# A change to a kernel

A Trainium2 kernel in Tile for eight cores. Each change is traced through the code before it is run; then its result is given, and at the end why.

## The inputs

From the reference program:

~~~python
kernel_name = 'mk_vit_tower_d1_tok_img2048_r4_e84625'
_drawn_inputs = setup_float32
def setup_float32(seed: int=0):
    np.random.seed(seed)
    _w = jnp.asarray
    def _rec_inputs():
        import jax
        import jax.numpy as jnp
        _rk = jax.random.key(0)
        x = -0.00178296 + 0.498989 * jax.random.normal(jax.random.fold_in(_rk, 1), (32, 256, 64, 2), jnp.float32)
        return x
    x = _rec_inputs()
    def _L0_tok_setup():
        import jax, jax.numpy as jnp
        import numpy as np
        H, N, CCH, LLEN = (256, 64, 1, 512)
        key = jax.random.key(0)
        k1, k2 = jax.random.split(key, 2)
        log_dt = jax.random.uniform(k1, (H,), jnp.float32, float(np.log(0.001)), float(np.log(0.1)))
        C = 0.5 * jax.random.normal(k2, (CCH, H, N, 2), jnp.float32)
        log_w_real = jnp.full((H, N), float(np.log(0.5)), jnp.float32)
        w_imag = jnp.broadcast_to(np.pi * jnp.arange(N, dtype=jnp.float32), (H, N)) + jnp.zeros((H, N), jnp.float32)
        return {'C': C, 'log_dt': log_dt, 'log_w_real': log_w_real, 'w_imag': w_imag, 'L': LLEN}
    _L0_tok_all = _L0_tok_setup()
    _L0_tok_in = {k: v for k, v in _L0_tok_all.items() if k in ('log_dt', 'log_w_real', 'w_imag')}
    del _L0_tok_all
    def _L0_attn_setup():
        import jax, jax.numpy as jnp
        import numpy as np
        key = jax.random.key(0)
        B, C, N = (8, 64, 512)
        x = jax.random.normal(key, (B, C, N), dtype=jnp.float32)
        return {'x': x}
    _L0_attn_all = _L0_attn_setup()
    _L0_attn_in = {k: v for k, v in _L0_attn_all.items() if k in ()}
    del _L0_attn_all
    def _L0_ffn_setup():
        import jax, jax.numpy as jnp
        import numpy as np
        B, S, D, E, FF, TOPK = (4, 512, 512, 8, 128, 2)
        key = jax.random.key(0)
        k0, k1, k2, k3, k4 = jax.random.split(key, 5)
        x = jax.random.normal(k0, (B, S, D), dtype=jnp.float32)
        router_w = jax.random.normal(k1, (E, D), dtype=jnp.float32) * 0.02
        w1 = jax.random.normal(k2, (E, D, FF), dtype=jnp.float32) * 0.02
        w2 = jax.random.normal(k3, (E, FF, D), dtype=jnp.float32) * 0.02
        w3 = jax.random.normal(k4, (E, D, FF), dtype=jnp.float32) * 0.02
        return {'x': x, 'router_w': router_w, 'w1': w1, 'w2': w2, 'w3': w3}
    _L0_ffn_all = _L0_ffn_setup()
    _L0_ffn_in = {k: v for k, v in _L0_ffn_all.items() if k in ('router_w', 'w1', 'w2', 'w3')}
    del _L0_ffn_all
    return {'x': x, 'L0_tok_log_dt': _L0_tok_in['log_dt'], 'L0_tok_log_w_real': _L0_tok_in['log_w_real'], 'L0_tok_w_imag': _L0_tok_in['w_imag'], 'L0_ffn_router_w': _L0_ffn_in['router_w'], 'L0_ffn_w1': _L0_ffn_in['w1'], 'L0_ffn_w2': _L0_ffn_in['w2'], 'L0_ffn_w3': _L0_ffn_in['w3']}
def setup_float32(seed=0):
    import zlib
    import numpy as np
    out = dict(_drawn_inputs(seed))
    spreads = {'L0_tok_log_w_real': (-0.6931471824645996, 0.2)}
    factors = {'L0_ffn_router_w': 3.686, 'L0_ffn_w1': 3.312, 'L0_ffn_w2': 3.242, 'L0_ffn_w3': 3.251}
    for name, (base, spread) in spreads.items():
        noise = np.random.default_rng([zlib.crc32(name.encode()), seed]).standard_normal(out[name].shape)
        drawn = base * np.exp(spread * noise) if base else spread * noise
        out[name] = jnp.asarray(drawn.astype(out[name].dtype))
    for name, factor in factors.items():
        out[name] = (out[name] * factor).astype(out[name].dtype)
    return out
def setup_inputs():
    return {k: jnp.asarray(v).astype(jnp.bfloat16) for k, v in setup_float32(0).items()}
~~~

## The kernel

This version passes the check below.

~~~python
import math
from contextlib import ExitStack
import numpy as np
import ml_dtypes
from concourse import mybir
from concourse.kernels.custom_comms.operand import get_peer_info
from concourse.libnrt import ArmIdentity
F32 = mybir.dt.float32
F16 = mybir.dt.float16
BF = mybir.dt.bfloat16
OP = mybir.AluOpType
AF = mybir.ActivationFunctionType
AX = mybir.AxisListType
G8 = [list(range(8))]
M8 = ("core_a", "core_b", "hbm")
HS = 64.0
SD = 2048.0
MAGIC = 12582912.0
TW = 2.0 * math.pi * (1 - 2e-5)
EPS = 1e-5
def input_shard_spec():
    return {
        "x": (None, M8, None, None),
        "L0_tok_log_dt": (M8,),
        "L0_tok_log_w_real": (M8, None),
        "L0_tok_w_imag": (M8, None),
    }
def _consts():
    c = np.zeros((128, 40), np.float32)
    c[:, 0:4] = (1, 128, 256, 384)
    c[:, 4:20] = np.arange(16)
    c[:, 20:28] = 16 * np.arange(8)
    off1 = np.where(np.arange(128) < 64, 0.25, 0.0)
    off2 = np.where(np.arange(128) < 64, 0.5, 0.25)
    c[:, 28] = off1
    c[:, 29] = off2
    c[:, 30] = TW * off1
    c[:, 31] = TW * off2
    c[:, 32] = TW * 0.25
    c[:, 33] = np.where(np.arange(128) < 64, 1.0, -1.0)
    c[:, 34:36] = -0.5
    return c
def _peer(arm, r):
    want = arm.logical - arm.logical % 8 + r
    for k in range(8):
        b = ArmIdentity(int(arm) - int(arm) % 8 + k, n=128)
        if b.logical == want:
            return b
    raise ValueError(r)
def kernel(tc, ins, outs):
    nc = tc.nc
    V, S, T, P = nc.vector, nc.scalar, nc.tensor, nc.gpsimd
    out = outs[0]
    x = ins["x"]
    cst_d = nc.inline_tensor(_consts(), name="cst_tab")
    idb_d = nc.inline_tensor(np.eye(128).astype(ml_dtypes.bfloat16), name="idb_tab")
    idh_d = nc.inline_tensor(np.eye(128).astype(np.float16), name="idh_tab")
    pid = nc.sync.partition_id()
    with (
        tc.sbuf_pool(name="const", bufs=1) as cp,
        tc.sbuf_pool(name="at", bufs=2) as ap,
        tc.psum_pool(name="ps", bufs=1) as pp,
        ExitStack() as stack,
    ):
        def bank(name):
            return pp.tile([128, 512], F32, name=name, tag="bank", bufs=8)
        def tp(name, dt=F16):
            return pp.tile([128, 1024], dt, name=name, tag="bank", bufs=8)
        cst = cp.tile([128, 40], F32, name="cst")
        idb = cp.tile([128, 128], BF, name="idb")
        idh = cp.tile([128, 128], F16, name="idh")
        recvg = [cp.tile([128, 8, 32, 2, 4], F16, name=f"recv{g}") for g in range(2)]
        recv = [recvg[b // 2][:, :, :, b % 2, :] for b in range(4)]
        w13 = cp.tile([128, 2, 8, 4, 128], BF, name="w13")
        w2 = cp.tile([128, 8, 512], BF, name="w2")
        rwn = cp.tile([8, 512], BF, name="rwn")
        rwT = cp.tile([128, 4, 8], F16, name="rwT")
        with tc.sbuf_pool(name="s1", bufs=1) as sp:
            ldb = sp.tile([128, 32], BF, name="ldb")
            lw2 = sp.tile([32, 2, 64], BF, name="lw2")
            wi2 = sp.tile([32, 2, 64], BF, name="wi2")
            xb = sp.tile([128, 8, 64, 2], BF, name="xb")
            dum = sp.tile([128, 2], F32, name="dum")
            V.memset(dum[:], 0.0)
            S.activation(dum[:, 0:1], dum[:, 1:2], AF.Exp)
            nc.sync.dma_start(out=lw2[:], in_=ins["L0_tok_log_w_real"][:, :].unsqueeze(1).to_broadcast([32, 2, 64]))
            nc.scalar.dma_start(out=idb[:], in_=idb_d[:, :])
            nc.sync.dma_start(out=wi2[:], in_=ins["L0_tok_w_imag"][:, :].unsqueeze(1).to_broadcast([32, 2, 64]))
            nc.scalar.dma_start(out=ldb[:], in_=ins["L0_tok_log_dt"][:].unsqueeze(0).to_broadcast([128, 32]))
            nc.sync.dma_start(out=cst[:], in_=cst_d[:, :])
            xr = x.rearrange("(s b) (q h) n r -> b q s (h n r)", b=4, q=4)
            for b in range(4):
                (nc.sync if b % 2 else nc.scalar).dma_start(
                    out=xb[32 * b : 32 * b + 32, :, :, :].rearrange("p h n r -> p (h n r)"),
                    in_=xr[b],
                )
            nc.sync.dma_start(out=idh[:], in_=idh_d[:, :])
            nc.sync.dma_start(out=rwn[:], in_=ins["L0_ffn_router_w"][:, :])
            for m, k in enumerate(("L0_ffn_w1", "L0_ffn_w3")):
                nc.sync.dma_start(
                    out=w13[:, m, :, :, :].rearrange("p e c f -> p e (c f)"),
                    in_=ins[k].rearrange("e (p c) f -> p e (c f)", c=4),
                )
            nc.sync.dma_start(out=w2[:], in_=ins["L0_ffn_w2"].rearrange("e f d -> f e d"))
            pt = tp("pt", BF)
            T.transpose(pt[:, 0:32], lw2[:].rearrange("h a n -> h (a n)"), idb[0:32, 0:32])
            T.transpose(pt[:, 32:64], wi2[:].rearrange("h a n -> h (a n)"), idb[0:32, 0:32])
            dt = sp.tile([128, 32], F32, name="dt")
            ww = sp.tile([128, 2, 32], F32, name="ww")
            wr, wi = ww[:, 0, :], ww[:, 1, :]
            S.activation(wr, pt[:, 0:32], AF.Exp)
            S.activation(dt[:], ldb[:], AF.Exp)
            V.tensor_copy(wi, pt[:, 32:64])
            ph = sp.tile([128, 32], F32, name="ph")
            tmp = sp.tile([128, 32], F32, name="tmp")
            na = sp.tile([128, 32], F32, name="na")
            ts = sp.tile([128, 2, 32, 4], F32, name="ts")
            es = sp.tile([128, 32, 4], F32, name="es")
            t = sp.tile([128, 32, 24], F32, name="t")
            ee = sp.tile([128, 32, 24], F32, name="ee")
            dn = sp.tile([128, 32], F32, name="dn")
            t2 = sp.tile([128, 32], F32, name="t2")
            kk = sp.tile([128, 32], F32, name="kk")
            lsm = cst[:, 0:4].unsqueeze(1).to_broadcast([128, 32, 4])
            lbg = cst[:, 4:28].unsqueeze(1).to_broadcast([128, 32, 24])
            V.scalar_tensor_tensor(na[:], wr, -1.0, dt[:], OP.mult, OP.mult)
            V.scalar_tensor_tensor(ph[:], wi, 1.0 / (2 * math.pi), dt[:], OP.mult, OP.mult)
            P.tensor_tensor(es[:], na[:].unsqueeze(2).to_broadcast([128, 32, 4]), lsm, OP.mult)
            P.tensor_tensor(ee[:], na[:].unsqueeze(2).to_broadcast([128, 32, 24]), lbg, OP.mult)
            V.tensor_scalar(tmp[:], ph[:], MAGIC, MAGIC, OP.add, OP.subtract)
            V.tensor_tensor(ph[:], ph[:], tmp[:], OP.subtract)
            S.activation(es[:], es[:], AF.Exp)
            last_exp = S.activation(ee[:], ee[:], AF.Exp)
            V.tensor_tensor(ts[:, 1, :, :], ph[:].unsqueeze(2).to_broadcast([128, 32, 4]), lsm, OP.mult)
            V.tensor_scalar(ts[:, 0, :, :], ts[:, 1, :, :], 0.25, None, OP.add)
            ys = sp.tile([128, 2, 32, 4], F32, name="ys")
            V.tensor_scalar(ys[:], ts[:], MAGIC, None, OP.add)
            V.scalar_tensor_tensor(ys[:], ys[:], MAGIC, ts[:], OP.subtract, OP.subtract)
            sin0 = S.activation(ys[:], ys[:], AF.Sin, scale=-TW)
            tc.add_manual_dep(
                sin0.ins, last_exp.ins.name,
                mybir.DependencyInfo(mybir.DependencyClass.NoSync, mybir.DependencyReason.DATA),
                reason="one table set at a time",
            )
            V.tensor_tensor(t[:], ph[:].unsqueeze(2).to_broadcast([128, 32, 24]), lbg, OP.mult)
            P.tensor_tensor(dn[:], wr, wr, OP.mult)
            P.tensor_tensor(t2[:], wi, wi, OP.mult)
            P.tensor_tensor(dn[:], dn[:], t2[:], OP.add)
            def trig(name, lo, hi, off, bias):
                n = hi - lo
                y = sp.tile([128, 32, n], F32, name="y_" + name)
                if off is None:
                    V.tensor_scalar(y[:], t[:, :, lo:hi], MAGIC, None, OP.add)
                else:
                    V.tensor_scalar(y[:], t[:, :, lo:hi], off, MAGIC, OP.add, OP.add)
                V.scalar_tensor_tensor(y[:], y[:], MAGIC, t[:, :, lo:hi], OP.subtract, OP.subtract)
                if bias is None:
                    i = S.activation(y[:], y[:], AF.Sin, scale=-TW)
                else:
                    i = S.activation(y[:], y[:], AF.Sin, scale=-TW, bias=bias)
                tc.add_manual_dep(
                    i.ins, sin0.ins.name,
                    mybir.DependencyInfo(mybir.DependencyClass.NoSync, mybir.DependencyReason.DATA),
                    reason="small angles first",
                )
                return y
            V.reciprocal(kk[:], dn[:])
            V.tensor_scalar(kk[:], kk[:], -2.0 * SD, None, OP.mult)
            rb = trig("rb", 0, 16, 0.25, cst[:, 32:33])
            q1 = trig("t1", 16, 24, cst[:, 28:29], cst[:, 30:31])
            rz = sp.tile([128, 2, 32, 4], F32, name="rz")
            a1 = sp.tile([128, 32], F32, name="a1")
            p1 = sp.tile([128, 2, 32], F32, name="p1")
            p2 = sp.tile([128, 2, 32], F32, name="p2")
            gg = sp.tile([128, 2, 32, 4], F32, name="gg")
            s1 = sp.tile([128, 2, 32, 3], F32, name="s1")
            s2 = sp.tile([128, 2, 32, 3], F32, name="s2")
            V.tensor_tensor(rz[:], ys[:], es[:].unsqueeze(1).to_broadcast([128, 2, 32, 4]), OP.mult)
            V.tensor_scalar(a1[:], rz[:, 0, :, 0], -1.0, None, OP.add)
            V.tensor_tensor(p1[:], ww[:], a1[:].unsqueeze(1).to_broadcast([128, 2, 32]), OP.mult)
            V.tensor_tensor(p2[:], ww[:], rz[:, 1:2, :, 0].to_broadcast([128, 2, 32]), OP.mult)
            V.tensor_tensor(p1[:, 0, :], p1[:, 0, :], p2[:, 1, :], OP.subtract)
            V.tensor_tensor(p1[:, 1, :], p1[:, 1, :], p2[:, 0, :], OP.add)
            V.tensor_tensor(gg[:, :, :, 0], p1[:], kk[:].unsqueeze(1).to_broadcast([128, 2, 32]), OP.mult)
            V.tensor_tensor(s1[:], rz[:, :, :, 1:4], gg[:, 0:1, :, 0:1].to_broadcast([128, 2, 32, 3]), OP.mult)
            V.tensor_tensor(s2[:], rz[:, :, :, 1:4], gg[:, 1:2, :, 0:1].to_broadcast([128, 2, 32, 3]), OP.mult)
            V.tensor_tensor(gg[:, 0, :, 1:4], s1[:, 0, :, :], s2[:, 1, :, :], OP.subtract)
            V.tensor_tensor(gg[:, 1, :, 1:4], s1[:, 1, :, :], s2[:, 0, :, :], OP.add)
            ca = sp.tile([128, 32, 4, 2], F16, name="ca")
            cb = sp.tile([128, 32, 4, 2], F16, name="cb")
            S.activation(ca[:], gg[:, 0, :, :].unsqueeze(3).to_broadcast([128, 32, 4, 2]), AF.Identity, scale=cst[:, 33:34])
            V.tensor_scalar(cb[:], gg[:, 1, :, :].unsqueeze(3).to_broadcast([128, 32, 4, 2]), -1.0, None, OP.mult)
            ib = trig("ib", 0, 16, None, None)
            q2 = trig("t2", 16, 24, cst[:, 29:30], cst[:, 31:32])
            rbh = sp.tile([128, 32, 16], F16, name="rbh")
            ibh = sp.tile([128, 32, 16], F16, name="ibh")
            t1d = sp.tile([128, 32, 8, 2], F16, name="t1d")
            t2d = sp.tile([128, 32, 8, 2], F16, name="t2d")
            eb, ea = ee[:, :, 0:16], ee[:, :, 16:24]
            V.tensor_tensor(rbh[:], rb[:], eb, OP.mult)
            V.tensor_tensor(
                t1d[:], q1[:].unsqueeze(3).to_broadcast([128, 32, 8, 2]), ea.unsqueeze(3).to_broadcast([128, 32, 8, 2]), OP.mult
            )
            V.tensor_tensor(ibh[:], ib[:], eb, OP.mult)
            V.tensor_tensor(
                t2d[:], q2[:].unsqueeze(3).to_broadcast([128, 32, 8, 2]), ea.unsqueeze(3).to_broadcast([128, 32, 8, 2]), OP.mult
            )
            xt = sp.tile([128, 4, 32, 8], BF, name="xt")
            xs = sp.tile([128, 4, 32, 8], BF, name="xs")
            for r, dst in ((0, xt), (1, xs)):
                px = tp("px", BF)
                for h in range(8):
                    for q in range(2):
                        T.transpose(px[64 * q : 64 * q + 64, 128 * h : 128 * h + 128], xb[:, h, :, q ^ r], idb[:])
                S.activation(
                    dst[:].rearrange("p b (q h) s -> p h b q s", q=4),
                    px[:].rearrange("p (h b q s) -> p h b q s", h=8, b=4, q=4),
                    AF.Copy,
                )
            v1 = sp.tile([128, 32, 128], F16, name="v1")
            v2 = sp.tile([128, 32, 128], F16, name="v2")
            d1 = sp.tile([128, 4, 32, 32], F16, name="d1")
            d2 = sp.tile([128, 4, 32, 32], F16, name="d2")
            def vprod(k):
                hs = slice(8 * k, 8 * k + 8)
                for dst, td, bb in ((v1, t1d, rbh), (v2, t2d, ibh)):
                    V.tensor_tensor(
                        dst[:, hs, :].rearrange("p h (a b t) -> p h a b t", a=8, t=2),
                        td[:, hs, :, :].unsqueeze(3).to_broadcast([128, 8, 8, 8, 2]),
                        bb[:, hs, :].rearrange("p h (b t) -> p h b t", t=2).unsqueeze(2).to_broadcast([128, 8, 8, 8, 2]),
                        OP.mult,
                    )
            def dprod(eng, dst, src, co, b):
                eng.tensor_tensor(
                    dst[:, b, :, :].rearrange("p h (a s t) -> p h a s t", a=4, t=2),
                    src[:, b, :, :].rearrange("p h (s t) -> p h s t", t=2).unsqueeze(2).to_broadcast([128, 32, 4, 4, 2]),
                    co[:].unsqueeze(3).to_broadcast([128, 32, 4, 4, 2]),
                    OP.mult,
                )
            for b in range(2):
                dprod(V, d1, xt, ca, b)
                dprod(V, d2, xs, cb, b)
            for b in range(2, 4):
                dprod(P, d1, xt, ca, b)
                dprod(P, d2, xs, cb, b)
            for k in range(4):
                vprod(k)
            rt = tp("rt", BF)
            for c in range(4):
                T.transpose(rt[:, c * 8 : c * 8 + 8], rwn[:].rearrange("e (p c) -> e c p", c=4)[:, c, :], idb[0:8, 0:8])
            S.activation(rwT[:].rearrange("p a b -> p (a b)"), rt[:, 0:32], AF.Copy)
            snd = [sp.tile([128, 8, 32, 2, 4], F16, name=f"snd{g}") for g in range(2)]
            with tc.collective(replica_groups=G8, shared_outs=[r[:] for r in recvg], sems=2) as cc:
                for g in range(2):
                    for k in range(4):
                        hp = bank("hp")
                        for j in range(8):
                            h = 8 * k + j
                            o = hp[:, 64 * j : 64 * j + 64]
                            for i, (vt, dd) in enumerate(((v1, d1), (v1, d2), (v2, d1), (v2, d2))):
                                T.matmul(o, vt[:, h, :], dd[:, 2 * g : 2 * g + 2, h, :], start=(i == 0), stop=(i == 3))
                        S.activation(
                            snd[g][:, :, 8 * k : 8 * k + 8, :, :].rearrange("p s h b a -> p (h b a) s"),
                            hp[:].rearrange("p (f s) -> p f s", s=8),
                            AF.Copy, scale=HS / SD,
                        )
                    n = cc.remote_dma_broadcast_einops(
                        recvg[g][:].rearrange("p r h b a -> p r (h b a)"),
                        snd[g][:].rearrange("p s h b a -> p s (h b a)"),
                        remote_sem=cc.sems[g], rearrange="R p S f -> S p R f",
                    )
                    cc.wait_inc(cc.sems[g], n, acquire=[recvg[g][:]])
        x2T = ap.tile([128, 4, 4, 256], F16, name="x2T", bufs=1)
        fp = stack.enter_context(tc.sbuf_pool(name="ff", bufs=2))
        rsd = fp.tile([128, 4, 2, 512], F16, name="rsd", bufs=1)
        me2 = ap.tile([128, 4, 2], F32, name="me2", bufs=1)
        yo = fp.tile([128, 4, 2, 512], BF, name="yo", bufs=1)
        idh2 = idh[:].unsqueeze(1).to_broadcast([128, 2, 128])
        gbs = {}
        def attention(b):
            def hT(a, c):
                return recv[b][:, 4 * c : 4 * c + 4, :, a].rearrange("p r h -> p (r h)")
            hn = tp("hn")
            for c in range(2):
                for a in range(4):
                    T.transpose(hn[:, c * 512 + a * 128 : c * 512 + a * 128 + 128], hT(a, c), idh[:])
            st = ap.tile([128, 2, 6], F32, name="st", bufs=4)
            mv = ap.tile([128, 2, 2], F32, name="mv", bufs=4)
            ve = ap.tile([128, 2], F32, name="ve", bufs=4)
            sg = ap.tile([128, 2], F32, name="sg", bufs=4)
            rs = ap.tile([128, 2], F32, name="rs", bufs=4)
            nm = ap.tile([128, 2], F32, name="nm", bufs=4)
            for c in range(2):
                V.bn_stats(st[:, c, :], hn[:, c * 512 : c * 512 + 512])
                V.bn_aggr(mv[:, c, :], st[:, c, :])
            V.tensor_scalar(ve[:], mv[:, :, 1], EPS * HS * HS, None, OP.add)
            P.tensor_tensor(rs[:], ve[:], cst[:, 34:36], OP.pow)
            V.tensor_scalar(sg[:], ve[:], 1.0 / HS, None, OP.mult)
            V.scalar_tensor_tensor(nm[:], mv[:, :, 0], -1.0, rs[:], OP.mult, OP.mult)
            nn = ap.tile([128, 2, 512], F16, name="nn", bufs=4)
            for c in range(2):
                S.activation(nn[:, c, :], hn[:, c * 512 : c * 512 + 512], AF.Identity, bias=nm[:, c : c + 1], scale=rs[:, c : c + 1])
            dgs = ap.tile([128, 2, 128], F16, name="dgs", bufs=4)
            P.tensor_tensor(dgs[:], idh2, sg[:].unsqueeze(2).to_broadcast([128, 2, 128]), OP.mult)
            yield
            pe = ap.tile([128, 4, 512], F16, name="pe", bufs=3)
            mx = ap.tile([128, 4], F32, name="mx", bufs=4)
            den = ap.tile([128, 4], F32, name="den", bufs=4)
            dgr = ap.tile([128, 4, 128], F16, name="dgr", bufs=4)
            for i in range(4):
                s = bank("s")
                for c in range(2):
                    T.matmul(s[:], nn[:, c, i * 128 : i * 128 + 128], nn[:, c, :], start=(c == 0), stop=(c == 1))
                V.tensor_reduce(mx[:, i : i + 1], s[:], AX.X, OP.max, negate=True)
                S.activation(pe[:, i, :], s[:], AF.Exp, bias=mx[:, i : i + 1], accum_out=den[:, i : i + 1])
                if i % 2:
                    sl = slice(i - 1, i + 1)
                    V.reciprocal(den[:, sl], den[:, sl])
                    P.tensor_tensor(dgr[:, sl, :], idh2, den[:, sl].unsqueeze(2).to_broadcast([128, 2, 128]), OP.mult)
            yield
            pT = ap.tile([128, 4, 512], F16, name="pT", bufs=2)
            for j in range(4):
                pt = bank("ptp")
                for i in range(4):
                    T.matmul(pt[:, i * 128 : i * 128 + 128], pe[:, i, j * 128 : j * 128 + 128], dgr[:, i, :], start=True, stop=True)
                S.activation(pT[:, j, :], pt[:], AF.Copy)
            yield
            uu = [bank("uu") for _ in range(2)]
            st2 = ap.tile([128, 2, 6], F32, name="st2", bufs=4)
            mv2 = ap.tile([128, 2, 2], F32, name="mv2", bufs=4)
            tv = ap.tile([128, 2], F32, name="tv", bufs=4)
            rr = ap.tile([128, 2], F32, name="rr", bufs=4)
            nm2 = ap.tile([128, 2], F32, name="nm2", bufs=4)
            sd2 = ap.tile([128, 2], F32, name="sd2", bufs=4)
            c2 = ap.tile([128, 2], F32, name="c2", bufs=4)
            x2 = ap.tile([128, 2, 512], F16, name="x2", bufs=3)
            for c in range(2):
                T.matmul(uu[c][:], dgs[:, c, :], nn[:, c, :], start=True, stop=False)
                for j in range(4):
                    T.matmul(uu[c][:], hT(j, c), pT[:, j, :], start=False, stop=(j == 3))
                V.bn_stats(st2[:, c, :], uu[c][:])
                V.bn_aggr(mv2[:, c, :], st2[:, c, :])
            V.scalar_tensor_tensor(tv[:], ve[:], EPS, mv2[:, :, 1], OP.mult, OP.add)
            P.tensor_tensor(rr[:], tv[:], cst[:, 34:36], OP.pow)
            V.scalar_tensor_tensor(nm2[:], mv2[:, :, 0], -1.0, rr[:], OP.mult, OP.mult)
            for c in range(2):
                S.activation(x2[:, c, :], uu[c][:], AF.Identity, bias=nm2[:, c : c + 1], scale=rr[:, c : c + 1])
            P.tensor_tensor(sd2[:], tv[:], rr[:], OP.mult)
            P.tensor_tensor(sd2[:], sd2[:], rs[:], OP.mult)
            sdx = ap.tile([128, 2], F32, name="sdx", bufs=4)
            P.tensor_copy(sdx[:], sd2[:])
            V.scalar_tensor_tensor(c2[:], mv[:, :, 0], 1.0 / HS, nm[:], OP.mult, OP.add)
            P.tensor_tensor(sd2[:], mv2[:, :, 0], rs[:], OP.mult)
            P.tensor_tensor(me2[:, b, :], sd2[:], c2[:], OP.add)
            for c in range(2):
                P.tensor_scalar(rsd[:, b, c, :], x2[:, c, :], sdx[:, c : c + 1], me2[:, b, c : c + 1], OP.mult, OP.add)
            yield
            xp = tp("xp")
            for d in range(4):
                for c in range(2):
                    T.transpose(
                        xp[:, d * 256 + c * 128 : d * 256 + c * 128 + 128],
                        x2[:, c, :].rearrange("p (l d) -> p d l", d=4)[:, d, :], idh[:],
                    )
            V.tensor_copy(x2T[:, b, :, :].rearrange("p a b -> p (a b)"), xp[:])
            yield
            gb = fp.tile([128, 8, 2, 128], F16, name="gb", bufs=3)
            gbs[b] = gb
            m8 = ap.tile([128, 2, 8], F32, name="m8", bufs=4)
            nm1 = ap.tile([128, 2], F32, name="nm1", bufs=4)
            e8 = ap.tile([128, 2, 8], F32, name="e8", bufs=4)
            g8 = ap.tile([128, 2, 8], F32, name="g8", bufs=4)
            gs = ap.tile([128, 2], F32, name="gs", bufs=4)
            g16 = ap.tile([128, 2, 8], F16, name="g16", bufs=4)
            sc8 = ap.tile([128, 2, 8], F32, name="sc8", bufs=4)
            rp = pp.tile([128, 2, 8], F32, name="rp", tag="bank", bufs=8)
            for c in range(2):
                for d in range(4):
                    T.matmul(rp[:, c, :], x2T[:, b, d, c * 128 : c * 128 + 128], rwT[:, d, :], start=(d == 0), stop=(d == 3))
            V.tensor_copy(sc8[:], rp[:])
            for c in range(2):
                V.max(m8[:, c, :], sc8[:, c, :])
            V.tensor_scalar(nm1[:], m8[:, :, 0], -1.0, None, OP.mult)
            for c in range(2):
                S.activation(e8[:, c, :], sc8[:, c, :], AF.Exp, bias=nm1[:, c : c + 1])
                V.scalar_tensor_tensor(g8[:, c, :], sc8[:, c, :], m8[:, c, 1:2], e8[:, c, :], OP.is_ge, OP.mult, accum_out=gs[:, c : c + 1])
            V.reciprocal(gs[:], gs[:])
            V.scalar_tensor_tensor(g16[:], g8[:], 0.5, gs[:].unsqueeze(2).to_broadcast([128, 2, 8]), OP.mult, OP.mult)
            yield
            gp = tp("gp")
            for c in range(2):
                T.transpose(gp[0:8, c * 128 : c * 128 + 128], g16[:, c, :], idh[:])
            gT = ap.tile([8, 256], F16, name="gT", bufs=4)
            V.tensor_copy(gT[:], gp[0:8, 0:256])
            gd = tc.dram_tile([8, 256], F16, name=f"gd{b}")
            nc.sync.dma_start(out=gd[:, :], in_=gT[:])
            nc.sync.dma_start(
                out=gb[:].rearrange("p e c t -> p (e c t)"),
                in_=gd.rearrange("e t -> (e t)").unsqueeze(0).to_broadcast([128, 2048]),
            )
            yield
        def ffn(b, c0, c1):
            gb = gbs[b]
            nt = 128 * (c1 - c0)
            tk = slice(128 * c0, 128 * c1)
            hm = fp.tile([128, 8, 256], F16, name="hm")
            for e2 in range(4):
                th = fp.tile([128, 2, 256], F32, name="th")
                u = fp.tile([128, 2, 256], F16, name="u")
                ug = fp.tile([128, 2, 256], F16, name="ug")
                es = slice(2 * e2, 2 * e2 + 2)
                xx = [bank("xx") for _ in range(2)]
                for m in range(2):
                    for k in range(2):
                        for d in range(4):
                            T.matmul(xx[m][:, k * nt : k * nt + nt], w13[:, m, 2 * e2 + k, d, :], x2T[:, b, d, tk], start=(d == 0), stop=(d == 3))
                x1 = xx[0][:, 0 : 2 * nt].rearrange("p (e t) -> p e t", e=2)
                x3 = xx[1][:, 0 : 2 * nt].rearrange("p (e t) -> p e t", e=2)
                S.activation(th[:, :, 0:nt], x1, AF.Tanh, scale=0.5)
                V.scalar_tensor_tensor(u[:, :, 0:nt], th[:, :, 0:nt], 1.0, x1, OP.add, OP.mult)
                V.tensor_tensor(ug[:, :, 0:nt], x3, u[:, :, 0:nt], OP.mult)
                P.tensor_tensor(hm[:, es, 0:nt], ug[:, :, 0:nt], gb[:, es, c0:c1, :].rearrange("p e c t -> p e (c t)"), OP.mult)
                yield
            for c in range(c0, c1):
                yy = bank("yy")
                for e in range(8):
                    T.matmul(yy[:], hm[:, e, (c - c0) * 128 : (c - c0) * 128 + 128], w2[:, e, :], start=(e == 0), stop=(e == 7))
                V.tensor_tensor(yo[:, b, c, :], yy[:], rsd[:, b, c, :], OP.add)
                yield
        o = out.rearrange("(r b) (t p) f -> p b t r f", r=8, p=128)
        def send(cc, k, b, c0, c1):
            for arm in tc.SwitchCoreId([mybir.EngineType.Pool], n=128):
                me = arm.logical % 8
                if me:
                    dst = _peer(arm, 0)
                    cc.remote_dma(
                        every[:, b, me - 1, c0:c1, :].rearrange("p c f -> p (c f)"),
                        yo[:, b, c0:c1, :].rearrange("p c f -> p (c f)"),
                        remote_sem=cc.sems[k], pid=dst.pa.pnc, routing_id=dst.pa.rid,
                        dma_engine_mask=get_peer_info(arm.pa, dst.pa).peer_dma_mask,
                    )
                else:
                    if k == 0:
                        cc.wait_entry_barrier(synchronizes=[every[:]])
                    n = sum(bin(get_peer_info(_peer(arm, r).pa, arm.pa).peer_dma_mask).count("1") for r in range(1, 8))
                    cc.wait_inc(cc.sems[k], n, acquire=[every[:, b, :, c0:c1, :]])
        def store(b, c0, c1):
            with tc.If(pid == 0):
                for c in range(c0, c1):
                    nc.sync.dma_start(out=o[:, b, c, 0, :], in_=yo[:, b, c, :])
                    nc.sync.dma_start(out=o[:, b, c, 1:8, :], in_=every[:, b, :, c, :])
        at = [attention(b) for b in range(4)]
        ff = [ffn(0, 0, 2), ffn(1, 0, 2), ffn(2, 0, 2), ffn(3, 0, 1), ffn(3, 1, 2)]
        if True:
            every = fp.tile([128, 4, 7, 2, 512], BF, name="every", bufs=1)
            with tc.collective(replica_groups=G8, shared_outs=[every[:]], sems=5) as cc:
                def run(order):
                    for w in order.split():
                        next((ff if w[0] == "f" else at)[int(w[1])], None)
                run("h0 s0 h1 h2 h3 p0 s1 u0 s2 p1 s3 x0 u1 r0 p2 p3 u2 g0 x1 u3 r1 f0 x2 f0 g1 r2 x3 f0 r3 f0 g2 f1 g3 f1 f0 f0 f1 f1")
                send(cc, 0, 0, 0, 2)
                run("f2 f2 f1 f1")
                send(cc, 1, 1, 0, 2)
                run("f2 f2 f3 f3")
                store(0, 0, 2)
                run("f2 f2")
                send(cc, 2, 2, 0, 2)
                store(1, 0, 2)
                run("f3 f3 f4 f4 f3")
                store(2, 0, 2)
                send(cc, 3, 3, 0, 1)
                run("f4 f4 f4")
                store(3, 0, 1)
                send(cc, 4, 3, 1, 2)
                store(3, 1, 2)
~~~

## The check

Each version is built for the chip and then run in the instruction-level simulator with its race detector on. The run must end, and the outputs must be finite and agree with the reference within bounds. A version can fail by a data race, a semaphore race, a deadlock, NaN or inf, wrong values, a read of memory that it has not written, or a refusal by the build. The simulator fills memory that was never written with NaN and refuses most reads of bytes that still belong to an earlier tile. Tile gives a tile its slot at its first write; tiles of one tag take their slots in the order in which the code first writes them, while other ready work may be reordered; a deadlock over slots is found when the kernel is built.

## Change 1, to the kernel above

~~~diff
--- before.py
+++ after.py
@@ -102,6 +102,12 @@
                     in_=ins[k].rearrange("e (p c) f -> p e (c f)", c=4),
                 )
             nc.sync.dma_start(out=w2[:], in_=ins["L0_ffn_w2"].rearrange("e f d -> f e d"))
+            def after(a, b, why):
+                tc.add_manual_dep(
+                    a.ins, b.ins.name,
+                    mybir.DependencyInfo(mybir.DependencyClass.NoSync, mybir.DependencyReason.DATA),
+                    reason=why,
+                )
             pt = tp("pt", BF)
             T.transpose(pt[:, 0:32], lw2[:].rearrange("h a n -> h (a n)"), idb[0:32, 0:32])
             T.transpose(pt[:, 32:64], wi2[:].rearrange("h a n -> h (a n)"), idb[0:32, 0:32])
@@ -137,15 +143,12 @@
             V.tensor_scalar(ys[:], ts[:], MAGIC, None, OP.add)
             V.scalar_tensor_tensor(ys[:], ys[:], MAGIC, ts[:], OP.subtract, OP.subtract)
             sin0 = S.activation(ys[:], ys[:], AF.Sin, scale=-TW)
-            tc.add_manual_dep(
-                sin0.ins, last_exp.ins.name,
-                mybir.DependencyInfo(mybir.DependencyClass.NoSync, mybir.DependencyReason.DATA),
-                reason="one table set at a time",
-            )
+            after(sin0, last_exp, "one table set at a time")
             V.tensor_tensor(t[:], ph[:].unsqueeze(2).to_broadcast([128, 32, 24]), lbg, OP.mult)
             P.tensor_tensor(dn[:], wr, wr, OP.mult)
             P.tensor_tensor(t2[:], wi, wi, OP.mult)
             P.tensor_tensor(dn[:], dn[:], t2[:], OP.add)
+            sins = []
             def trig(name, lo, hi, off, bias):
                 n = hi - lo
                 y = sp.tile([128, 32, n], F32, name="y_" + name)
@@ -158,11 +161,8 @@
                     i = S.activation(y[:], y[:], AF.Sin, scale=-TW)
                 else:
                     i = S.activation(y[:], y[:], AF.Sin, scale=-TW, bias=bias)
-                tc.add_manual_dep(
-                    i.ins, sin0.ins.name,
-                    mybir.DependencyInfo(mybir.DependencyClass.NoSync, mybir.DependencyReason.DATA),
-                    reason="small angles first",
-                )
+                after(i, sin0, "small angles first")
+                sins.append(i)
                 return y
             V.reciprocal(kk[:], dn[:])
             V.tensor_scalar(kk[:], kk[:], -2.0 * SD, None, OP.mult)
@@ -198,11 +198,11 @@
             t2d = sp.tile([128, 32, 8, 2], F16, name="t2d")
             eb, ea = ee[:, :, 0:16], ee[:, :, 16:24]
             V.tensor_tensor(rbh[:], rb[:], eb, OP.mult)
-            V.tensor_tensor(
+            P.tensor_tensor(
                 t1d[:], q1[:].unsqueeze(3).to_broadcast([128, 32, 8, 2]), ea.unsqueeze(3).to_broadcast([128, 32, 8, 2]), OP.mult
             )
             V.tensor_tensor(ibh[:], ib[:], eb, OP.mult)
-            V.tensor_tensor(
+            P.tensor_tensor(
                 t2d[:], q2[:].unsqueeze(3).to_broadcast([128, 32, 8, 2]), ea.unsqueeze(3).to_broadcast([128, 32, 8, 2]), OP.mult
             )
             xt = sp.tile([128, 4, 32, 8], BF, name="xt")
@@ -212,11 +212,12 @@
                 for h in range(8):
                     for q in range(2):
                         T.transpose(px[64 * q : 64 * q + 64, 128 * h : 128 * h + 128], xb[:, h, :, q ^ r], idb[:])
-                S.activation(
+                xc = S.activation(
                     dst[:].rearrange("p b (q h) s -> p h b q s", q=4),
                     px[:].rearrange("p (h b q s) -> p h b q s", h=8, b=4, q=4),
                     AF.Copy,
                 )
+                after(xc, last_exp, "exponentials first")
             v1 = sp.tile([128, 32, 128], F16, name="v1")
             v2 = sp.tile([128, 32, 128], F16, name="v2")
             d1 = sp.tile([128, 4, 32, 32], F16, name="d1")
@@ -245,6 +246,9 @@
                 dprod(P, d2, xs, cb, b)
             for k in range(4):
                 vprod(k)
+            warm = S.activation(dum[:, 0:1], dum[:, 1:2], AF.Exp)
+            for i in sins:
+                after(warm, i, "table set of the attention")
             rt = tp("rt", BF)
             for c in range(4):
                 T.transpose(rt[:, c * 8 : c * 8 + 8], rwn[:].rearrange("e (p c) -> e c p", c=4)[:, c, :], idb[0:8, 0:8])
@@ -365,7 +369,6 @@
             V.tensor_copy(x2T[:, b, :, :].rearrange("p a b -> p (a b)"), xp[:])
             yield
             gb = fp.tile([128, 8, 2, 128], F16, name="gb", bufs=3)
-            gbs[b] = gb
             m8 = ap.tile([128, 2, 8], F32, name="m8", bufs=4)
             nm1 = ap.tile([128, 2], F32, name="nm1", bufs=4)
             e8 = ap.tile([128, 2, 8], F32, name="e8", bufs=4)
@@ -398,16 +401,22 @@
                 out=gb[:].rearrange("p e c t -> p (e c t)"),
                 in_=gd.rearrange("e t -> (e t)").unsqueeze(0).to_broadcast([128, 2048]),
             )
+            gbs[b] = gb
             yield
         def ffn(b, c0, c1):
-            gb = gbs[b]
+            todo = []
+            def gates():
+                while b in gbs and todo:
+                    es, ug = todo.pop(0)
+                    g = gbs[b][:, es, c0:c1, :].rearrange("p e c t -> p e (c t)")
+                    P.tensor_tensor(hm[:, es, 0:nt], ug[:, :, 0:nt], g, OP.mult)
             nt = 128 * (c1 - c0)
             tk = slice(128 * c0, 128 * c1)
             hm = fp.tile([128, 8, 256], F16, name="hm")
             for e2 in range(4):
                 th = fp.tile([128, 2, 256], F32, name="th")
                 u = fp.tile([128, 2, 256], F16, name="u")
-                ug = fp.tile([128, 2, 256], F16, name="ug")
+                ug = fp.tile([128, 2, 256], F16, name="ug", bufs=4)
                 es = slice(2 * e2, 2 * e2 + 2)
                 xx = [bank("xx") for _ in range(2)]
                 for m in range(2):
@@ -419,8 +428,10 @@
                 S.activation(th[:, :, 0:nt], x1, AF.Tanh, scale=0.5)
                 V.scalar_tensor_tensor(u[:, :, 0:nt], th[:, :, 0:nt], 1.0, x1, OP.add, OP.mult)
                 V.tensor_tensor(ug[:, :, 0:nt], x3, u[:, :, 0:nt], OP.mult)
-                P.tensor_tensor(hm[:, es, 0:nt], ug[:, :, 0:nt], gb[:, es, c0:c1, :].rearrange("p e c t -> p e (c t)"), OP.mult)
+                todo.append((es, ug))
+                gates()
                 yield
+            gates()
             for c in range(c0, c1):
                 yy = bank("yy")
                 for e in range(8):
@@ -457,7 +468,7 @@
                 def run(order):
                     for w in order.split():
                         next((ff if w[0] == "f" else at)[int(w[1])], None)
-                run("h0 s0 h1 h2 h3 p0 s1 u0 s2 p1 s3 x0 u1 r0 p2 p3 u2 g0 x1 u3 r1 f0 x2 f0 g1 r2 x3 f0 r3 f0 g2 f1 g3 f1 f0 f0 f1 f1")
+                run("h0 h1 s0 h2 h3 s1 p0 s2 u0 p1 s3 u1 x0 p2 u2 r0 p3 x1 f0 r1 u3 g0 x2 f0 g1 r2 f0 x3 f0 g2 r3 f1 f1 f0 g3 f0 f1 f1")
                 send(cc, 0, 0, 0, 2)
                 run("f2 f2 f1 f1")
                 send(cc, 1, 1, 0, 2)
~~~

### Trace

**Step 1. The hunks in order.**
- `def after(a, b, why)`: helper around `tc.add_manual_dep`, touches no memory.
- `after(sin0, last_exp, ...)`: the old block in helper form. `sins = []` is a Python list.
- `trig`: the old edge in helper form, plus `sins.append(i)`.
- `t1d`, `t2d`: products move from `V` to `P`.
- `xc` gets an edge to `last_exp`; it reads the two `px` tiles (tag `bank`).
- `warm`: a second Exp on `dum`, with edges to every member of `sins`.
- `gbs[b] = gb` moves from stage r to the end of stage g.
- `ffn`: `gb` is looked up late, `todo` and `gates()` are added, and `ug` goes to `bufs=4`.
- `run(...)`: the first order string changes. Tags `bank`, `pe`, `pT`, `x2`, `gb`, `hm` and `ug` are affected.

**Step 2. Direction and cycles of the new edges.** The old code passed `sin0.ins, last_exp.ins.name` to put the sine after the exponential, and `after(a, b)` passes the same positions, so `a` follows `b`. For `xc`: could `last_exp` need something that waits on `xc`? `last_exp` needs `ee`, written by `P` from `na`, which comes from `wr` and `dt`. `wr` reads the `pt` bank tile, the first `bank` tile written. The two `px` tiles take the second and third of eight slots. Nothing on the path to `last_exp` needs `xt`, `xs` or a later bank. For `warm`: `sins` holds rb, t1, ib and t2, all traced earlier, and none reads `dum`. Every edge joins two ScalarE instructions and points backwards in the code, so no cycle forms.

**Step 3. `warm` and its bytes.** It reads `dum[:, 1:2]`, which `V.memset(dum[:], 0.0)` wrote, and overwrites column 0, which nobody reads. `dum` belongs to `s1`, and the line stands inside that `with`. The loop variable `i` at kernel level is not captured by any closure: `trig` has its own `i`. Exp of zero is 1, finite.

**Step 4. `t1d`, `t2d` on GpSimd.** The output is F16 `[128, 32, 8, 2]`; the inputs `q1` / `q2` and `ea` are F32 with a zero-step last dimension, all in SBUF tiles. The Trainium skill's PSUM page bars GpSimd from PSUM, and no PSUM operand appears here. All operands cover partitions 0 to 127 equally, so each Q7 core stays in its own sixteen partitions. `q1` and `q2` come from ScalarE, `ee` from ScalarE after `P`; the reader is `vprod` on `V`. These are tracked tile accesses, so Tile supplies the waits. The products do not depend on the `P` `dprod` calls that follow, and those need only `ca`, `cb`, `xt`, `xs`; no circle arises. The value is the same product rounded to F16.

**Step 5. Is each generator advanced the right number of times?** The attention has seven yields: h, s, p, u, x, r, g. In the new string, index 0 occurs as h0 s0 p0 u0 x0 r0 g0, index 1 as h1 s1 p1 u1 x1 r1 g1, and indices 2 and 3 likewise; each has seven, in stage order. `ffn(0, 0, 2)` has six yields (four trips, two `yy`). `f0` occurs after x1, x2, r2, x3, then after `f1 f1`, then after g3: six. `f1` occurs four times, and `run("f2 f2 f1 f1")` supplies two more. So `yo[:, 0]` is complete before `send(cc, 0, 0, 0, 2)`, and `yo[:, 1]` before `send(cc, 1, ...)`.

**Step 6. Late gates, by hand.** f0 trip 1 comes after x0 and before g0. Its matmuls read `x2T[:, 0]`, written in x0. It appends `(slice(0,2), ug)`; `0 in gbs` is false, so nothing is issued. Then r1 u3 g0 x2 run; g0 traces both DMAs and only then sets `gbs[0]`. f0 trip 2 appends `slice(2,4)`, and `gates()` pops both. Trips 3 and 4 gate `slice(4,6)` and `slice(6,8)` at once. f0 call 5 resumes with `todo` empty, and `yy` reads `hm[:, 0..7]`, all written. For the others: g1 precedes the first f1, g2 the first f2, g3 the first f3 and f4. So `todo` never carries an item into the `yy` loop.

Inside `gates`, `es` and `ug` are assigned locally, so the loop's names are not disturbed; `hm` and `nt` are closure cells bound before the first call. Had `gbs[b]` still been set at stage r, a gate could have been traced before the DMA that writes `gb`; the moved line, after that DMA, excludes it.

**Step 7. Slots under the new order.**
- `ug`, four slots: the first is held from f0 trip 1 to trip 2, where its reader is issued. The fifth `ug` is f1's first, later in the code than that reader.
- `hm`, two slots: first writes are f0 trip 2, f1 trip 1, then f2 trip 1, after f0's last `yy`. f3 begins after f1's sixth call, and f4 after f2's sixth.
- `pe`, three: s3 is the fourth writer and needs p0; the string has p0 before s2 and s3.
- `pT`, two: p2 needs u0 and p3 needs u1. The string reads `u0 p1 s3 u1 x0 p2 u2 r0 p3`, so both hold.
- `x2`, three: u3 needs x0 and the `rsd` ops of u0; both come earlier.
- `gb`, three: g3 needs all reads of `gb` 0, the last at f0 trip 4, right after x3. The string continues `g2 r3 f1 f1 f0 g3`, so the reader precedes the writer.

The remaining attention tags have four slots for four batches.

**Step 8. Banks.** Does any `bank` tile now live across a yield? hn, s, ptp, uu, xp, rp, gp, xx and yy are each drained within the stage that writes them. The delayed gate keeps only `ug` in SBUF, not `xx`: `x3` is consumed by `V.tensor_tensor(ug...)` in the same trip. So the delayed gate keeps no `bank` tile live across a yield.

**Step 9. Space.** `ug` grows by 2 × 1024 B per partition. The `const`, `at` and `ff` pools sum to about 194,000 B against the about 208 KiB the Trainium skill's SBUF page gives as usable, leaving roughly 18 KiB. `s1` gains no tile.

**Step 10. Collective and stores.** `every`, the semaphores `cc.sems[0..4]` and all sends and stores are untouched. The string changes only work traced before the first send, and that send still reads a finished `yo[:, 0]`.

**Step 11. Weighing.** No fault was found. The riskiest new access is the gate of f0's first trip, which reads `gb` 0 and a held `ug` after a yield. The line `gbs[b] = gb` after the broadcast DMA, with f0 trip 4 standing ahead of g3, closes it. The forecast is that the version runs to the end with matching values; what doubt remains lies with the scheduler's handling of the added edges.

Verdict before the run: it passes the check (chance of passing: 92 in 100).

### Result

The version passed the check.

## Why change 1 passed

A near version read memory that it had not written, or went out of bounds:

~~~text
concourse.bass_interp.WorkerFailure: Worker process crashed during simulation: 1 (exit code 1), 2 (exit code 1), 3 (exit code 1), 4 (exit code 1), 5 (exit code 1), 6 (exit code 1), 7 (exit code 1), 8 (exit code 1)
Worker 1 raised RuntimeError: Attempt to read data for sbuf tensor gb_1002 (id: 141) accessed memory that's uninitialized
(The other workers' errors are in this exception's `raised`, and on stderr.)
~~~

From that version to this one:

~~~diff
--- before.py
+++ after.py
@@ -370,5 +370,4 @@
             yield
             gb = fp.tile([128, 8, 2, 128], F16, name="gb", bufs=3)
-            gbs[b] = gb
             m8 = ap.tile([128, 2, 8], F32, name="m8", bufs=4)
             nm1 = ap.tile([128, 2], F32, name="nm1", bufs=4)
@@ -403,7 +402,13 @@
                 in_=gd.rearrange("e t -> (e t)").unsqueeze(0).to_broadcast([128, 2048]),
             )
+            gbs[b] = gb
             yield
         def ffn(b, c0, c1):
-            gb = gbs[b]
+            todo = []
+            def gates():
+                while b in gbs and todo:
+                    es, ug = todo.pop(0)
+                    g = gbs[b][:, es, c0:c1, :].rearrange("p e c t -> p e (c t)")
+                    P.tensor_tensor(hm[:, es, 0:nt], ug[:, :, 0:nt], g, OP.mult)
             nt = 128 * (c1 - c0)
             tk = slice(128 * c0, 128 * c1)
@@ -412,5 +417,5 @@
                 th = fp.tile([128, 2, 256], F32, name="th")
                 u = fp.tile([128, 2, 256], F16, name="u")
-                ug = fp.tile([128, 2, 256], F16, name="ug")
+                ug = fp.tile([128, 2, 256], F16, name="ug", bufs=4)
                 es = slice(2 * e2, 2 * e2 + 2)
                 xx = [bank("xx") for _ in range(2)]
@@ -424,6 +429,8 @@
                 V.scalar_tensor_tensor(u[:, :, 0:nt], th[:, :, 0:nt], 1.0, x1, OP.add, OP.mult)
                 V.tensor_tensor(ug[:, :, 0:nt], x3, u[:, :, 0:nt], OP.mult)
-                P.tensor_tensor(hm[:, es, 0:nt], ug[:, :, 0:nt], gb[:, es, c0:c1, :].rearrange("p e c t -> p e (c t)"), OP.mult)
+                todo.append((es, ug))
+                gates()
                 yield
+            gates()
             for c in range(c0, c1):
                 yy = bank("yy")
~~~

The place most easily broken is the first trip of `ffn(0, 0, 2)`. The new order string runs `r0 p3 x1 f0 r1 u3 g0 x2 f0`, so that trip is traced before g0 issues the broadcast DMA that fills `gb`. In the near version `gbs[b] = gb` stood in stage r and `ffn` took `gb = gbs[b]` at its start. The lookup succeeded after r0, and the gate product on `P` read `gb` with no writer yet traced. Tile orders a reader after the writers traced before it, so nothing made this read follow the DMA. The message says exactly that: "sbuf tensor gb_1002 (id: 141) accessed memory that's uninitialized"; the tile is likely batch 0's, since only f0 precedes its own g.

Here `gbs[b] = gb` follows the DMA, and `while b in gbs and todo` leaves `(es, ug)` in `todo` until then. At f0 trip 2, after g0, the held product and that trip's own are both issued. The waiting `ug` keeps its slot until then. The pool's two slots would already suffice, since the third `ug` is written only at trip 3, so `bufs=4` is slack and not part of the repair. The kernel before the change placed `g0` ahead of the first `f0`, which protected the early lookup. The deciding rule, that a read must be traced after the write that fills it, comes from the code's order and the message.

The trace in hindsight. The forecast was right. Step 6 decided it: it put f0 trip 1 before g0, traced the deferral to trip 2, and named the early `gbs[b]` as the failure that the moved line excludes, which is what the near version showed. Recounted: seven attention stages per batch, six `f0` calls, four `f1` calls plus two in the next `run`, and the slots of `ug`, `gb`, `pe`, `pT` and `x2`. The pool total of step 9 comes to 192,384 B before padding, which agrees with its rounded figure. The pass settles the closing doubt over the scheduler and the added edges in the simulator; a chip run is not run.

To carry over. When a Tile kernel's stage order is changed so that a consumer may be traced ahead of a producer stage, check that each handle reaches the consumer only after the instruction that writes its tile, and that the held operands keep their slots until then.
